# A change to a kernel

A Trainium2 kernel in Tile for eight cores. Each change is traced through the code before it is run; then its result is given, and at the end why.

## The inputs

From the reference program:

~~~python
kernel_name = 'mk_adj_resnorm_d4_adj_r2_1aa055'
~~~

The reference program's inputs, by name, type and shape, before any split over the cores:

~~~text
x: bfloat16 [8, 1024, 128]
adj: bfloat16 [8, 1024, 1024]
nodemask: bfloat16 [8, 1024]
L0_gnn_Wq: bfloat16 [128, 128]
L0_gnn_Wk: bfloat16 [128, 128]
L0_gnn_Wv: bfloat16 [128, 128]
L0_gnn_Wo: bfloat16 [128, 128]
L0_gnn_bo: bfloat16 [128]
L1_gnn_W_w: bfloat16 [128, 128]
L1_gnn_W_b: bfloat16 [128]
L1_gnn_a_w: bfloat16 [256]
L1_gnn_a_b: bfloat16 [1]
L2_gnn_W: bfloat16 [128, 128]
L2_gnn_bW: bfloat16 [128]
L2_gnn_wai: bfloat16 [1, 128]
L2_gnn_bai: bfloat16 [1]
L2_gnn_waj: bfloat16 [1, 128]
L2_gnn_baj: bfloat16 [1]
L3_gnn_W: bfloat16 [128, 128]
L3_gnn_b: bfloat16 [128]
~~~

## The kernel

This version passes the check below. Lines that stand in the diff are not repeated here, as marked.

~~~python
import contextlib
import concourse.bass as bass
from concourse import mybir
from concourse.libnrt import PhysicalAddress, get_dma_mask_from_physical, logical_to_physical_core_id
from concourse.masks import make_identity
BF = mybir.dt.bfloat16
F32 = mybir.dt.float32
ACT = mybir.ActivationFunctionType
OP = mybir.AluOpType
PSUM = bass.MemoryType.PSUM
EPS = 1e-5
def input_shard_spec():
    ax = ("core_a", "core_b", "hbm")
    return {
        "x": (ax, None, None),
        "adj": (ax, None, None),
        "nodemask": (ax, None),
    }
def kernel(tc, ins, outs):
    nc = tc.nc
    out = outs[0]
    NB = 8
    pe, dve, act, pool = nc.tensor, nc.vector, nc.scalar, nc.gpsimd
    QBS = [(0, 1), (1, 1), (2, 2), (4, 2), (6, 2)]
    with contextlib.ExitStack() as es:
        cst = es.enter_context(tc.tile_pool(name="cst", bufs=1))
        big = es.enter_context(tc.tile_pool(name="big", bufs=1))
        wk = es.enter_context(tc.tile_pool(name="wk", bufs=2))
        sm = es.enter_context(tc.tile_pool(name="sm", bufs=4))
        ep = es.enter_context(tc.tile_pool(name="ep", bufs=9))
# ... lines 31 to 43 stand in the diff
            return v.rearrange("p (a b) -> p a b", b=shape[2]) if len(shape) == 3 else v
# ... lines 45 to 50 stand in the diff
        wnames = ["L0_gnn_Wq", "L0_gnn_Wk", "L0_gnn_Wv", "L0_gnn_Wo", "L1_gnn_W_w", "L2_gnn_W", "L3_gnn_W"]
        act.dma_start(wn[1][:], ins[wnames[1]][:, :])
        act.dma_start(wn[0][:], ins[wnames[0]][:, :])
        act.preload_act_table_set("natural_log_exp_and_others")
        ident = cst.tile([128, 128], BF, name="ident")
        make_identity(nc, ident[:])
        cen = cst.tile([128, 128], BF, name="cen")
        pool.tensor_scalar(cen[:], ident[:], 1.0 / 128.0, None, op0=OP.subtract)
        av = ins["adj"][0, :, :].rearrange("(p b) j -> p b j", b=NB)
        an = [None] * NB
        for b0, nb in [(0, 1)]:
            t = big.tile([128, nb, 1024], BF, name=f"an{b0}")
            nc.sync.dma_start(t[:], av[:, b0:b0 + nb, :])
            for i in range(nb):
                an[b0 + i] = t[:, i, :]
        nc.sync.dma_start(wn[2][:], ins[wnames[2]][:, :])
        for b0, nb in [(1, 2), (3, 2), (5, 3)]:
            t = big.tile([128, nb, 1024], BF, name=f"an{b0}")
            nc.sync.dma_start(t[:], av[:, b0:b0 + nb, :])
            for i in range(nb):
                an[b0 + i] = t[:, i, :]
        for i in range(3, 7):
            nc.sync.dma_start(wn[i][:], ins[wnames[i]][:, :])
        cols = cst.tile([128, 8], BF, name="cols")
        nc.sync.dma_start(cols[:, 0:1], ins["L1_gnn_a_w"][128:256].unsqueeze(1))
        nc.sync.dma_start(cols[:, 1:2], ins["L2_gnn_wai"][0, :].unsqueeze(1))
        nc.sync.dma_start(cols[:, 2:3], ins["L2_gnn_waj"][0, :].unsqueeze(1))
        nc.sync.dma_start(cols[:, 3:4], ins["L2_gnn_bW"][:].unsqueeze(1))
        nc.sync.dma_start(cols[:, 4:5], ins["L2_gnn_bai"][:].partition_broadcast(128))
        nc.sync.dma_start(cols[:, 5:6], ins["L2_gnn_baj"][:].partition_broadcast(128))
        rows = cst.tile([1, 4, 128], BF, name="rows")
        for i, n in enumerate(["L0_gnn_bo", "L1_gnn_W_b", "L2_gnn_bW", "L3_gnn_b"]):
            nc.sync.dma_start(rows[:, i, :], ins[n][:].unsqueeze(0))
        pid = nc.sync.partition_id()
        nmask = cst.tile([128, NB], BF, name="nmask")
        nc.sync.dma_start(nmask[:], ins["nodemask"][0, :].rearrange("(p b) -> p b", b=NB))
        ones1 = cst.tile([1, 128], BF, name="ones1")
        dve.memset(ones1[:], 1.0)
        epst = cst.tile([128, 2], F32, name="epst")
        dve.memset(epst[:, 0:1], EPS)
        dve.memset(epst[:, 1:2], 1.0 + 1e-8)
        hmb = cst.tile([128, 8, 256], BF, name="hmb")
        hm = cst.tile([128, 8], F32, name="hm")
        dve.memset(hm[:], 1.0)
# ... lines 95 to 102 stand in the diff
        kT = [big.tile([128, 512], BF, name=f"kT{i}") for i in range(2)]
        qmp = tc.alloc_tile_pool(name="qmp", bufs=1)
        qm = [qmp.tile([128, 8, 128 * nb], BF, name=f"qm{i}") for i, (b0, nb) in enumerate(QBS)]
        vp = [big.tile([128, 4, 8, 17], BF, name=f"vp{i}") for i in range(2)]
        AT = big.tile([128, NB, 1024], BF, name="AT")
        WT = big.tile([128, NB, 1024], BF, name="WT")
        MT = big.tile([128, NB, 1024], BF, name="MT")
        hs = big.tile([128, NB, 129], F32, name="hs")
        y1 = big.tile([128, NB, 128], BF, name="y1")
        x1b = big.tile([128, NB, 128], F32, name="x1b")
        g1 = big.tile([128, NB, 130], BF, name="g1")
        bias_bc = cst.tile([128, 2, 128], F32, name="bias_bc")
        wTa = big.tile([128, 4, 132], BF, name="wTa")
        rowc = cst.tile([1, 3, 132], BF, name="rowc")
        def tr(ps_ap, in_ap):
            pe.transpose(ps_ap, in_ap, ident[:])
        def xTb(b):
            return xT[b // 4][:, (b % 4) * 128:(b % 4 + 1) * 128]
        def kTb(b):
            return kT[b // 4][:, (b % 4) * 128:(b % 4 + 1) * 128]
        psS = tc.alloc_tile_pool(name="psS", bufs=3, space=PSUM)
# ... lines 124 to 130 stand in the diff
        for b in range(4):
            tr(px0[:, b, :], x_nat[:, b, :])
# ... lines 133 to 139 stand in the diff
        qs0 = wk.tile([128, 256], BF, name="qs0", tag="qs")
        dve.tensor_copy(qs0[:, 0:128], pq[:])
        act.copy(kT[0][:, 0:128], pk[:, 0:128])
        for h in range(2):
            dve.tensor_tensor(out=qm[0][:, 4 * h:4 * h + 4, :], in0=hmb[:, 4 * h:4 * h + 4, 0:128], in1=qs0[:, 0:128].unsqueeze(1).to_broadcast([128, 4, 128]), op=OP.mult)
        pe.matmul(pk[:, 128:512], lhsT=wqk[:, 0, :], rhs=xT[0][:, 128:512], start=True, stop=True)
        act.copy(kT[0][:, 128:512], pk[:, 128:512])
        px1 = psS.tile([128, 4, 128], BF, name="px1", tag="s")
# ... lines 148 to 234 stand in the diff
            pool.tensor_tensor(out=cab[:, 1:2], in0=cols[:, 4:5], in1=cols[:, 5:6], op=OP.add)
# ... lines 236 to 281 stand in the diff
            for i in range(nb):
# ... lines 283 to 303 stand in the diff
                act.activation(ef[:, b0 + i:b0 + i + 1], src[i][:, 128:129], ACT.Exp, scale=rs1[:, b0 + i:b0 + i + 1])
            for i in range(nb):
# ... lines 306 to 320 stand in the diff
                for g in range(nb):
                    units.append((qi, b0, nb, kt, g))
        NU = len(units)
        sc, pt_, accs = {}, {}, {}
        def emit_qk(u):
            qi, b0, nb, kt, g = units[u]
            nh = 8 // nb
            s = psS.tile([128, nh, 128 * nb], F32, name="s", tag="s")
            for w in range(2):
                hh = nh // 2
                pe.matmul(s[:, hh * w:hh * (w + 1), :], lhsT=kTb(kt), rhs=qm[qi][:, g * nh + hh * w:g * nh + hh * (w + 1), :], start=True, stop=True)
            sc[u] = s
        def emit_exp(u):
            qi, b0, nb, kt, g = units[u]
            nh = 8 // nb
            e = ep.tile([128, nh, 128 * nb], BF, name="e", tag="e")
            act.activation(e[:], sc.pop(u)[:], ACT.Exp, scale=0.25)
            pt_[u] = e
        def emit_wt(u, eng):
            qi, b0, nb, kt, g = units[u]
            nh = 8 // nb
            e = pt_[u]
            p = pp.tile([128, nh, 128 * nb], BF, name="p", tag="p")
            eng.tensor_tensor(
                out=p[:], in0=e[:],
                in1=WT[:, kt, b0 * 128:(b0 + nb) * 128].unsqueeze(1).to_broadcast([128, nh, 128 * nb]), op=OP.mult)
            pt_[u] = p
        def emit_av(u):
            qi, b0, nb, kt, g = units[u]
            nh = 8 // nb
            if kt == 0 and g == 0:
                accs[qi] = psA.tile([128, 2, 8, 17], F32, name="acc", tag="acc")
            acc = accs[qi]
            p = pt_.pop(u)
            for hh in range(nh):
                for i in range(nb):
                    pe.matmul(
# ... lines 358 to 424 stand in the diff
        ini = cst.tile([1, 2, 130], BF, name="ini")
        dve.memset(ini[:], 0.0)
        dve.memset(ini[:, :, 128:129], 1e-30)
        def new_acc(name, init):
            t = [psL.tile([128, 2, 130], F32, name=f"{name}{g}", tag=f"pa{g}") for g in range(4)]
            for g in range(4):
                pe.matmul(t[g][:], lhsT=ones1[:], rhs=init, start=True, stop=False, skip_group_check=True)
            return t
        def agg(pa, c, w, lhs, rhs, stop):
            for b in range(8):
                pe.matmul(pa[b // 2][:, b % 2, 0:w], lhsT=lhs(c, b), rhs=rhs, start=False, stop=stop, skip_group_check=True)
        zin = cst.tile([1, 2, 130], BF, name="zin")
        dve.memset(zin[:], 0.0)
# ... lines 438 to 444 stand in the diff
        x2 = big.tile([128, NB, 128], BF, name="x2")
        y2 = big.tile([128, NB, 128], BF, name="y2")
        g2 = big.tile([128, NB, 130], BF, name="g2")
        dis = cst.tile([128, NB], F32, name="dis")
        G = big.tile([128, 1024], BF, name="G")
        Fp = cst.tile([128, NB], F32, name="Fp")
        H = cst.tile([128, NB], F32, name="H")
        rd1 = cst.tile([128, NB], F32, name="rd1")
        ss2 = cst.tile([128, NB], F32, name="ss2")
        rs2 = cst.tile([128, NB], F32, name="rs2")
        db = big.tile([128, NB, 128], F32, name="db")
        x2T = big.tile([128, NB, 128], BF, name="x2T")
        def square(src, acc_):
            junk = wk.tile([128, 128], BF, name="junk", tag="junk", bufs=4)
            act.activation(junk[:], src, ACT.Square, accum_out=acc_)
        for g in range(4):
            bs = slice(2 * g, 2 * g + 2)
            dve.reciprocal(rd1[:, bs], pa[g][:, :, 128])
            for b in (2 * g, 2 * g + 1):
                dve.scalar_tensor_tensor(out=y2[:, b, :], in0=pa[g][:, b % 2, 0:128], scalar=rd1[:, b:b + 1], in1=x1b[:, b, :], op0=OP.mult, op1=OP.add)
                square(y2[:, b, :], ss2[:, b:b + 1])
            act.activation(rs2[:, bs], ss2[:, bs], ACT.Ln, scale=1.0 / 128.0, bias=epst[:, 0:1])
            act.activation(rs2[:, bs], rs2[:, bs], ACT.Exp, scale=-0.5)
            for b in (2 * g, 2 * g + 1):
                dve.tensor_scalar(x2[:, b, :], y2[:, b, :], rs2[:, b:b + 1], None, op0=OP.mult)
            pt = psL.tile([128, 2, 128], BF, name="pt", tag=f"x{g % 2}")
            for i in range(2):
                tr(pt[:, i, :], x2[:, 2 * g + i, :])
            dve.tensor_copy(x2T[:, bs, :], pt[:])
            if g % 2:
                pg = psA.tile([128, 512], F32, name="pg", tag="acc")
                pe.matmul(pg[:], lhsT=va[:], rhs=x2T[:, 2 * g - 2:2 * g + 2, :], start=True, stop=True)
# ... lines 477 to 483 stand in the diff
                act.activation(H[:, b:b + 1], pz[:, 128:129], ACT.Exp, scale=0.8)
                if i == 0:
                    act.activation(g2[:, b, 0:128], pz[:, 0:128], ACT.Copy, scale=Fp[:, b:b + 1])
                else:
                    dve.tensor_scalar(g2[:, b, 0:128], pz[:, 0:128], Fp[:, b:b + 1], None, op0=OP.mult)
            pool.tensor_copy(g2[:, bs, 128], Fp[:, bs])
        nH = cst.tile([128, NB], F32, name="nH")
        g2h = big.tile([128, NB, 130], BF, name="g2h")
        RELU = {1: pool, 2: dve, 4: pool, 5: dve, 7: dve}
        for c in RELU:
            pool.tensor_scalar(nH[:, c:c + 1], H[:, c:c + 1], -1.0, None, op0=OP.mult)
        for c in RELU:
            pool.tensor_scalar(g2h[:, c, 0:129], g2[:, c, 0:129], H[:, c:c + 1], None, op0=OP.mult)
        pa2 = new_acc("pb", ini[:])
        for c in range(8):
            t2 = ep.tile([128, 1024], BF, name="t2", tag="e")
            if c in RELU:
                act.activation(t2[:], G[:], ACT.Relu, bias=nH[:, c:c + 1])
            else:
                dve.tensor_scalar(t2[:], G[:], H[:, c:c + 1], None, op0=OP.max)
            p2 = pp.tile([128, 1024], BF, name="p2", tag="p")
            RELU.get(c, dve).tensor_tensor(out=p2[:], in0=t2[:], in1=MT[:, c, :], op=OP.mult)
            if c in RELU:
                agg(pa2, c, 129, lambda c, b: MT[:, c, b * 128:(b + 1) * 128], g2h[:, c, 0:129], False)
            agg(pa2, c, 129, lambda c, b: p2[:, b * 128:(b + 1) * 128], g2[:, c, 0:129], c == 7)
        for g in range(4):
            bs = slice(2 * g, 2 * g + 2)
            act.activation(dis[:, bs], pa[g][:, :, 129], ACT.Ln, bias=epst[:, 1:2])
        act.activation(dis[:], dis[:], ACT.Exp, scale=-0.5)
        for b in range(NB):
            pool.tensor_scalar(db[:, b, :], bias_bc[:, 1, :], dis[:, b:b + 1], None, op0=OP.mult)
        x3 = big.tile([128, NB, 128], BF, name="x3")
        y3 = big.tile([128, NB, 128], BF, name="y3")
        g3 = big.tile([128, NB, 128], BF, name="g3")
        ss3 = cst.tile([128, NB], F32, name="ss3")
        rs3 = cst.tile([128, NB], F32, name="rs3")
        rd3 = cst.tile([128, NB], F32, name="rd3")
        dr3 = cst.tile([128, NB], F32, name="dr3")
        mdis = cst.tile([128, NB], F32, name="mdis")
        y3T = big.tile([128, NB, 128], BF, name="y3T")
        pool.tensor_tensor(out=mdis[:], in0=dis[:], in1=nmask[:], op=OP.mult)
        for g in range(4):
            bs = slice(2 * g, 2 * g + 2)
            dve.reciprocal(rd3[:, bs], pa2[g][:, :, 128])
            for b in (2 * g, 2 * g + 1):
                dve.scalar_tensor_tensor(out=y3[:, b, :], in0=pa2[g][:, b % 2, 0:128], scalar=rd3[:, b:b + 1], in1=x2[:, b, :], op0=OP.mult, op1=OP.add)
                square(y3[:, b, :], ss3[:, b:b + 1])
            pt = psL.tile([128, 2, 128], BF, name="pt", tag=f"x{g % 2}")
            for i in range(2):
                tr(pt[:, i, :], y3[:, 2 * g + i, :])
# ... lines 534 to 540 stand in the diff
            for b in (2 * g, 2 * g + 1):
                dve.scalar_tensor_tensor(out=g3[:, b, :], in0=pz[:, b % 2, :], scalar=dr3[:, b:b + 1], in1=db[:, b, :], op0=OP.mult, op1=OP.add)
                pool.tensor_scalar(x3[:, b, :], y3[:, b, :], rs3[:, b:b + 1], None, op0=OP.mult)
        x4 = [big.tile([128, 2, 128], BF, name=f"x4{g}") for g in range(4)]
        qmp.release()
        evp = es.enter_context(tc.tile_pool(name="evp", bufs=1))
        ev = [evp.tile([128, 7, 256], BF, name=f"ev{g}") for g in range(4)]
        ov = out[:, :, :].rearrange("r (p b) f -> p r (b f)", b=NB)
        y4 = big.tile([128, NB, 128], BF, name="y4")
        st4 = cst.tile([128, NB, 6], F32, name="st4")
        mv4 = cst.tile([128, NB, 2], F32, name="mv4")
        rs4 = cst.tile([128, NB], F32, name="rs4")
        with tc.collective(replica_groups=[list(range(8))], shared_outs=[e[:] for e in ev], sems=4) as cc:
            pa3 = new_acc("pc", zin[:])
            for c in range(8):
                agg(pa3, c, 128, ATb, g3[:, c, :], False)
                pe.matmul(pa3[c // 2][:, c % 2, 0:128], lhsT=ident[:], rhs=g3[:, c, :], start=False, stop=(c == 7), skip_group_check=True)
            for g in range(4):
                bs = slice(2 * g, 2 * g + 2)
                for b in (2 * g, 2 * g + 1):
                    rl = wk.tile([128, 128], BF, name="rl", tag="rl", bufs=4)
                    act.activation(rl[:], pa3[g][:, b % 2, 0:128], ACT.Relu, scale=mdis[:, b:b + 1])
                    dve.tensor_tensor(out=y4[:, b, :], in0=rl[:], in1=x3[:, b, :], op=OP.add)
                    dve.bn_stats(out=st4[:, b, :], in_=y4[:, b, :])
                    dve.bn_aggr(out=mv4[:, b, :], in_=st4[:, b, :])
                act.activation(rs4[:, bs], mv4[:, bs, 1], ACT.Ln, bias=epst[:, 0:1])
                act.activation(rs4[:, bs], rs4[:, bs], ACT.Exp, scale=-0.5)
                for b in (2 * g, 2 * g + 1):
                    dve.tensor_scalar(x4[g][:, b % 2, :], y4[:, b, :], mv4[:, b, 0:1], rs4[:, b:b + 1], op0=OP.subtract, op1=OP.mult)
                for arm in tc.SwitchCoreId([mybir.EngineType.Pool], n=128):
                    rank = arm.logical % 8
                    phys = [logical_to_physical_core_id(arm.logical - rank + q, arm.node_id_4, trn_type="TRN2") for q in range(8)]
                    masks = [get_dma_mask_from_physical(phys[q], phys[0]) for q in range(8)]
                    if rank:
                        pa_ = PhysicalAddress.from_phys(phys[0])
                        cc.remote_dma(ev[g][:, rank - 1, :], x4[g][:].rearrange("p b f -> p (b f)"), remote_sem=cc.sems[g],
                                      pid=pa_.pnc, routing_id=pa_.rid, dma_engine_mask=masks[rank])
                    else:
                        if g == 0:
                            cc.wait_entry_barrier(synchronizes=[])
                        cc.wait_inc(cc.sems[g], sum(bin(m).count("1") for m in masks[1:]), acquire=[ev[g][:]])
                with tc.If(pid == 0):
                    nc.sync.dma_start(ov[:, 0, g * 256:(g + 1) * 256], x4[g][:].rearrange("p b f -> p (b f)"))
                    nc.sync.dma_start(ov[:, 1:8, g * 256:(g + 1) * 256], ev[g][:])
~~~

## The check

Each version is built for the chip and then run in the instruction-level simulator with its race detector on. The run must end, and the outputs must be finite and agree with the reference within bounds. A version can fail by a data race, a semaphore race, a deadlock, NaN or inf, wrong values, a read of memory that it has not written, or a refusal by the build. The simulator fills memory that was never written with NaN and refuses most reads of bytes that still belong to an earlier tile. Tile gives a tile its slot at its first write; tiles of one tag take their slots in the order in which the code first writes them, while other ready work may be reordered; a deadlock over slots is found when the kernel is built. The race detector takes semaphore waits and drains, with what follows from them, as order. Queue order serves between TensorE's matmuls and transposes, except in the row-tile case below; on another engine it does not order a compute instruction's write after an earlier compute instruction's read, whatever the distance. It also counts as data races, when nothing orders them, two engines on one PSUM bank and 32-partition quadrant, reads included; two matmuls from different row tiles of one tiling mode into one bank and quadrant; and two Pool instructions in which different Q7 cores both read or both write the same 16 partitions, the cores being counted from each operand's start partition. A wait on an engine's compute instruction covers its earlier compute instructions. Most reads of SBUF or PSUM bytes last written under another tensor's name are refused, padding included.

## Change 1, to the kernel above

~~~diff
--- before.py
+++ after.py
@@ -31,13 +31,11 @@
         pp = es.enter_context(tc.tile_pool(name="pp", bufs=9))
         psM = es.enter_context(tc.tile_pool(name="psM", bufs=1, space=PSUM))
         mbank = psM.tile([128, 2, 256], F32, name="mbank", tag="m")
-        turn = [0]
-        def half(shape, dt):
-            turn[0] ^= 1
-            v = mbank[:, turn[0], :]
+        def half(lane, shape, dt):
             n = 1
             for d in shape[1:]:
                 n *= d
+            v = mbank[:, lane, :]
             if dt is not F32:
                 v = v.bitcast(dt)
             v = v[:, 0:n]
@@ -45,6 +43,8 @@
         psA = es.enter_context(tc.tile_pool(name="psA", bufs=1, space=PSUM))
         ms = contextlib.ExitStack()
         ms.enter_context(tc.manual_schedule())
+        wrm = cst.tile([128, 512], BF, name="wrm")
+        dve.memset(wrm[:], 0.0)
         x_nat = big.tile([128, NB, 128], BF, name="x_nat")
         nc.sync.dma_start(x_nat[:], ins["x"][0, :, :].rearrange("(p b) f -> p b f", b=NB))
         wn = [big.tile([128, 128], BF, name=f"wn{i}") for i in range(7)]
@@ -95,8 +95,6 @@
         pool.affine_select(out=hm[:], in_=hm[:], pattern=[[-16, 8]], compare_op=OP.is_ge, fill=0.0, base=0, channel_multiplier=1)
         pool.affine_select(out=hm[:], in_=hm[:], pattern=[[16, 8]], compare_op=OP.is_ge, fill=0.0, base=15, channel_multiplier=-1)
         dve.tensor_copy(hmb[:], hm[:].unsqueeze(2).to_broadcast([128, 8, 256]))
-        wrm = cst.tile([128, 512], BF, name="wrm")
-        dve.memset(wrm[:], 0.0)
         xT = [big.tile([128, 512], BF, name=f"xT{i}") for i in range(2)]
         wT = [big.tile([128, 132], BF, name=f"wT{i}") for i in range(7)]
         wqk = big.tile([128, 2, 128], BF, name="wqk")
@@ -124,7 +122,7 @@
         pwm = psS.tile([128, 512], F32, name="pwm", tag="s")
         for _ in range(7):
             pe.matmul(pwm[:], lhsT=wrm[:, 0:128], rhs=wrm[:], start=True, stop=True)
-        pw = half([128, 2, 128], BF)
+        pw = half(0, [128, 2, 128], BF)
         tr(pw[:, 0, :], wn[1][:])
         tr(pw[:, 1, :], wn[0][:])
         px0 = psA.tile([128, 4, 128], BF, name="px0", tag="acc")
@@ -133,7 +131,7 @@
         dve.tensor_copy(wqk[:], pw[:])
         dve.tensor_copy(xT[0][:, 0:128], px0[:, 0, :])
         act.copy(xT[0][:, 128:512], px0[:, 1:4, :].rearrange("p b f -> p (b f)"))
-        pq = half([128, 128], F32)
+        pq = half(1, [128, 128], F32)
         pe.matmul(pq[:], lhsT=wqk[:, 1, :], rhs=xTb(0), start=True, stop=True)
         pk = psS.tile([128, 512], F32, name="pk", tag="s")
         pe.matmul(pk[:, 0:128], lhsT=wqk[:, 0, :], rhs=xTb(0), start=True, stop=True)
@@ -148,87 +146,84 @@
         for b in range(4):
             tr(px1[:, b, :], x_nat[:, 4 + b, :])
         dve.tensor_copy(xT[1][:], px1[:].rearrange("p b f -> p (b f)"))
-        def at_block(b, eng=None):
+        def at_block(ln, b, eng=None):
             for hf in range(2):
-                pt = half([128, 4, 128], BF)
+                yield "P"
+                pt = half(ln, [128, 4, 128], BF)
                 for c in range(4):
                     tr(pt[:, c, :], an[b][:, 4 * hf + c:1024:8])
-                yield
+                yield "D"
                 dve.tensor_copy(AT[:, 4 * hf:4 * hf + 4, b * 128:(b + 1) * 128], pt[:])
                 if hf:
                     dve.tensor_scalar(WT[:, :, b * 128:(b + 1) * 128], AT[:, :, b * 128:(b + 1) * 128], 1e-6, None, op0=OP.add)
-                yield
             if eng is None:
-                yield
+                yield "D"
             (eng or dve).tensor_scalar(MT[:, :, b * 128:(b + 1) * 128], AT[:, :, b * 128:(b + 1) * 128], 0.0, None, op0=OP.is_gt)
-            if eng is None:
-                yield
-        def q_block(qi):
+        def q_block(ln, qi):
             b0, nb = QBS[qi]
-            pq = half([128, 256], F32)
+            yield "P"
+            pq = half(ln, [128, 256], F32)
             for i in range(nb):
                 pe.matmul(pq[:, i * 128:(i + 1) * 128], lhsT=wqk[:, 1, :], rhs=xTb(b0 + i), start=True, stop=True)
-            yield
+            yield "D"
             qs = wk.tile([128, 256], BF, name="qs", tag="qs")
             dve.tensor_copy(qs[:, 0:128 * nb], pq[:, 0:128 * nb])
-            yield
-            yield
+            yield "D"
             dve.tensor_tensor(out=qm[qi][:], in0=hmb[:, :, 0:128 * nb], in1=qs[:, 0:128 * nb].unsqueeze(1).to_broadcast([128, 8, 128 * nb]), op=OP.mult)
-            yield
-        def k_half1():
+        def k_half1(ln):
             for hf in range(2):
-                pk = half([128, 256], F32)
+                yield "P"
+                pk = half(ln, [128, 256], F32)
                 pe.matmul(pk[:], lhsT=wqk[:, 0, :], rhs=xT[1][:, hf * 256:(hf + 1) * 256], start=True, stop=True)
-                yield
+                yield "D"
                 dve.tensor_copy(kT[1][:, hf * 256:(hf + 1) * 256], pk[:])
-                yield
-        def v_quarter(q):
+        def v_quarter(ln, q):
             if q == 0:
+                yield "P"
                 pool.memset(vp[0][:, :, :, 16:17], 1.0)
                 pool.memset(vp[1][:, :, :, 16:17], 1.0)
-                pw = half([128, 128], BF)
+                pw = half(ln, [128, 128], BF)
                 tr(pw[:], wn[2][:])
-                yield
+                yield "D"
                 dve.tensor_copy(wT[2][:, 0:128], pw[:])
-                yield
             hf, o = q // 2, 2 * (q % 2)
-            pv = half([128, 2, 128], F32)
+            yield "P"
+            pv = half(ln, [128, 2, 128], F32)
             for b in range(2):
                 pe.matmul(pv[:, b, :], lhsT=xT[hf][:, (o + b) * 128:(o + b + 1) * 128], rhs=wT[2][:, 0:128], start=True, stop=True)
-            yield
+            yield "D"
             dve.tensor_copy(vp[hf][:, o:o + 2, :, 0:16], pv[:].rearrange("p b (h d) -> p b h d", d=16))
-            yield
         wai_bc = cst.tile([128, 128], BF, name="wai_bc")
         bw_bc = cst.tile([128, 128], BF, name="bw_bc")
         wsum = cst.tile([128, 1], BF, name="wsum")
         va = cst.tile([128, 128], BF, name="va")
         cab = cst.tile([128, 2], F32, name="cab")
-        def weights_a():
+        def weights(ln):
             for o in (0, 2):
-                pw2 = half([128, 2, 128], F32)
+                yield "P"
+                pw2 = half(ln, [128, 2, 128], F32)
                 for i in range(2):
                     pe.matmul(pw2[:, i, :], lhsT=wn[3 + o + i][:], rhs=(cen if o + i < 3 else ident)[:], start=True, stop=True)
-                yield
+                yield "D"
                 dve.tensor_copy(wTa[:, o:o + 2, 0:128], pw2[:])
-                if not o:
-                    yield
-            pool.tensor_copy(wai_bc[:], cols[:, 1:2].to_broadcast([128, 128]))
-            pool.tensor_copy(bw_bc[:], cols[:, 3:4].to_broadcast([128, 128]))
-            pool.tensor_tensor(out=wsum[:], in0=cols[:, 1:2], in1=cols[:, 2:3], op=OP.add)
+            yield "D"
+            dve.tensor_copy(wai_bc[:], cols[:, 1:2].to_broadcast([128, 128]))
+            dve.tensor_copy(bw_bc[:], cols[:, 3:4].to_broadcast([128, 128]))
+            dve.tensor_tensor(out=wsum[:], in0=cols[:, 1:2], in1=cols[:, 2:3], op=OP.add)
             rsum = cst.tile([1, 3], F32, name="rsum")
             dve.tensor_reduce(out=rsum[:], in_=rows[:, 0:3, :], axis=mybir.AxisListType.X, op=OP.add)
-            pool.tensor_scalar(rsum[:], rsum[:], 1.0 / 128.0, None, op0=OP.mult)
-            pool.memset(rowc[:], 0.0)
+            yield "D"
+            dve.tensor_scalar(rsum[:], rsum[:], 1.0 / 128.0, None, op0=OP.mult)
+            dve.memset(rowc[:], 0.0)
             for i in range(3):
-                pool.tensor_scalar(rowc[:, i, 0:128], rows[:, i, :], rsum[:, i:i + 1], None, op0=OP.subtract)
-            yield
-        def weights_b():
-            pr = half([128, 136], F32)
+                dve.tensor_scalar(rowc[:, i, 0:128], rows[:, i, :], rsum[:, i:i + 1], None, op0=OP.subtract)
+            yield "P"
+            pr = half(ln, [128, 136], F32)
             pe.matmul(pr[:, 132:133], lhsT=wn[4][:], rhs=cols[:, 0:1], start=True, stop=True)
             pe.matmul(pr[:, 133:134], lhsT=wn[5][:], rhs=cols[:, 2:3], start=True, stop=True)
             pe.matmul(pr[:, 0:128], lhsT=wn[5][:], rhs=wai_bc[:], start=True, stop=True)
             pe.matmul(pr[:, 128:129], lhsT=bw_bc[:], rhs=wsum[:], start=True, stop=True)
-            yield
+            yield "D"
             dve.tensor_copy(wTa[:, 1:3, 128], pr[:, 132:134])
             dve.tensor_copy(va[:], pr[:, 0:128])
             dve.tensor_copy(cab[:, 0:1], pr[:, 128:129])
@@ -236,46 +231,48 @@
             pool.tensor_tensor(out=cab[:, 1:2], in0=cab[:, 1:2], in1=cab[:, 0:1], op=OP.add)
             pool.tensor_scalar(cab[:, 1:2], cab[:, 1:2], -0.8, None, op0=OP.mult)
             pool.memset(g1[:, :, 129:130], 1.0)
-            yield
-            pb = half([128, 2, 128], F32)
+            yield "P"
+            pb = half(ln, [128, 2, 128], F32)
             pe.matmul(pb[:, 0, :], lhsT=ones1[:], rhs=rowc[:, 1, 0:128], start=True, stop=True)
             pe.matmul(pb[:, 1, :], lhsT=ones1[:], rhs=rows[:, 3, :], start=True, stop=True)
-            yield
+            yield "D"
             dve.tensor_copy(bias_bc[:], pb[:])
-            yield
         st1 = cst.tile([128, NB, 6], F32, name="st1")
         rs1 = cst.tile([128, NB], F32, name="rs1")
         ef = cst.tile([128, NB], F32, name="ef")
-        def post0(qi, acc):
+        def post0(ln, qi, acc):
             b0, nb = QBS[qi]
             bs = slice(b0, b0 + nb)
+            last = qi == len(QBS) - 1
+            yield "D"
             r = sm.tile([128, 2, 8], F32, name="r", tag="r")
             dve.reciprocal(r[:, 0:nb, :], acc[:, 0:nb, :, 16])
             at = wk.tile([128, 2, 8, 16], BF, name="at", tag="at")
             dve.tensor_tensor(
                 out=at[:, 0:nb].rearrange("p a h d -> p (a h) d"), in0=acc[:, 0:nb, :, 0:16].rearrange("p a h d -> p (a h) d"),
                 in1=r[:, 0:nb].rearrange("p a h -> p (a h)").unsqueeze(2).to_broadcast([128, nb * 8, 16]), op=OP.mult)
-            yield
-            yield
-            pt2 = half([128, 2, 128], BF)
+            yield "D"
+            yield "D"
+            yield "P"
+            pt2 = half(ln, [128, 2, 128], BF)
             for i in range(nb):
                 tr(pt2[:, i, :], at[:, i, :, :].rearrange("p h d -> p (h d)"))
-            yield
+            yield "D"
             atT = wk.tile([128, 2, 128], BF, name="atT", tag="atT")
             dve.tensor_copy(atT[:, 0:nb], pt2[:, 0:nb])
-            yield
-            po = half([128, 2, 128], F32)
+            yield "P"
+            po = half(ln, [128, 2, 128], F32)
             for i in range(nb):
                 pe.matmul(po[:, i, :], lhsT=xTb(b0 + i), rhs=cen[:], start=True, stop=False)
                 pe.matmul(po[:, i, :], lhsT=ones1[:], rhs=rowc[:, 0, 0:128], start=False, stop=False)
                 pe.matmul(po[:, i, :], lhsT=atT[:, i, :], rhs=wTa[:, 0, 0:128], start=False, stop=True)
-            yield
+            yield "D"
             dve.tensor_copy(y1[:, bs, :], po[:, 0:nb])
-            yield
-            pt3 = half([128, 2, 128], BF)
+            yield "P"
+            pt3 = half(ln, [128, 2, 128], BF)
             for i in range(nb):
                 tr(pt3[:, i, :], y1[:, b0 + i, :])
-            yield
+            yield "D"
             yT = wk.tile([128, 2, 128], BF, name="yT", tag="yT")
             dve.tensor_copy(yT[:, 0:nb], pt3[:, 0:nb])
             mv = sm.tile([128, 2, 2], F32, name="mv", tag="mv")
@@ -283,21 +280,24 @@
                 dve.bn_stats(out=st1[:, b0 + i, :], in_=y1[:, b0 + i, :])
             for i in range(nb):
                 dve.bn_aggr(out=mv[:, i, :], in_=st1[:, b0 + i, :])
-            yield
-            last = qi == len(QBS) - 1
             src = []
-            for i in range(nb):
-                ph = half([128, 129], F32)
-                pe.matmul(ph[:], lhsT=yT[:, i, :], rhs=wTa[:, 1, 0:129], start=True, stop=True)
-                src.append(ph[:])
-                if not last:
-                    yield
+            if last:
+                yield "P"
+                ph = psA.tile([128, 2, 129], F32, name="ph", tag="acc")
+                for i in range(nb):
+                    pe.matmul(ph[:, i, :], lhsT=yT[:, i, :], rhs=wTa[:, 1, 0:129], start=True, stop=True)
+                    src.append(ph[:, i, :])
+            else:
+                for i in range(nb):
+                    yield "P"
+                    ph = half(ln, [128, 129], F32)
+                    pe.matmul(ph[:], lhsT=yT[:, i, :], rhs=wTa[:, 1, 0:129], start=True, stop=True)
+                    yield "D"
                     dve.tensor_copy(hs[:, b0 + i, :], ph[:])
-                    src[i] = hs[:, b0 + i, :]
-                    yield
-            if not last:
-                yield
-                yield
+                    src.append(hs[:, b0 + i, :])
+                yield "A"
+                yield "A"
+            yield "A"
             act.activation(rs1[:, bs], mv[:, 0:nb, 1], ACT.Ln, bias=epst[:, 0:1])
             act.activation(rs1[:, bs], rs1[:, bs], ACT.Exp, scale=-0.5)
             for i in range(nb):
@@ -306,15 +306,17 @@
                 b = b0 + i
                 pool.tensor_scalar(x1b[:, b, :], y1[:, b, :], rs1[:, b:b + 1], None, op0=OP.mult)
                 pool.tensor_tensor(out=x1b[:, b, :], in0=x1b[:, b, :], in1=bias_bc[:, 0, :], op=OP.add)
-            yield
             if not last:
-                yield
-                yield
+                yield "A"
+                yield "A"
+            yield "D"
             for i in range(nb):
                 b = b0 + i
                 dve.tensor_scalar(g1[:, b, 0:128], src[i][:, 0:128], rs1[:, b:b + 1], ef[:, b:b + 1], op0=OP.mult, op1=OP.mult)
-            (pool if not last else act).__getattribute__("tensor_copy" if not last else "copy")(g1[:, bs, 128], ef[:, bs])
-            yield
+            if last:
+                act.copy(g1[:, bs, 128], ef[:, bs])
+            else:
+                pool.tensor_copy(g1[:, bs, 128], ef[:, bs])
         units = []
         for qi, (b0, nb) in enumerate(QBS):
             for kt in range(8):
@@ -358,67 +360,84 @@
                         acc[:, i, g * nh + hh, :], lhsT=p[:, hh, i * 128:(i + 1) * 128],
                         rhs=vp[kt // 4][:, kt % 4, g * nh + hh, :],
                         start=(kt == 0 and g == 0 and hh == 0 and i == 0), stop=(kt == 7), skip_group_check=True)
-        bg = []
-        cur = []
-        def add(deadline, steps, gen):
-            bg.append([deadline, steps, gen])
-            bg.sort(key=lambda t: t[0])
-        def step_bg():
-            while cur or bg:
-                if not cur:
-                    cur.append(bg.pop(0))
-                try:
-                    next(cur[0][2])
-                    cur[0][1] -= 1
+        class Lane:
+            def __init__(self):
+                self.todo, self.cur, self.kind, self.deadline = [], None, None, None
+            def add(self, begin, deadline, gen):
+                self.todo.append((begin, deadline, gen))
+            def load(self, u):
+                if self.cur is None and self.todo and self.todo[0][0] <= u:
+                    _, self.deadline, self.cur = self.todo.pop(0)
+                    self.kind = next(self.cur)
+                return self.cur is not None
+            def step(self, u, kinds):
+                if self.load(u) and self.kind in kinds:
+                    try:
+                        self.kind = next(self.cur)
+                    except StopIteration:
+                        self.cur = None
                     return True
-                except StopIteration:
-                    cur.pop()
-            return False
-        def backlog():
-            return sum(max(t[1], 0) for t in cur + bg)
-        add(0, 4, at_block(0, pool))
-        add(2, 4, k_half1())
-        add(5, 4, q_block(1))
-        add(6, 4, v_quarter(0))
-        add(8, 2, v_quarter(1))
-        add(9, 4, at_block(1, pool))
-        add(10, 2, v_quarter(2))
-        add(12, 2, v_quarter(3))
-        start = {7: [(14, 4, lambda: q_block(2)), (16, 4, lambda: at_block(2, pool)), (17, 4, lambda: at_block(3, pool)),
-                     (19, 4, weights_a), (20, 4, weights_b)],
-                 17: [(30, 4, lambda: q_block(3)), (32, 6, lambda: at_block(4)), (33, 6, lambda: at_block(5))],
-                 33: [(46, 4, lambda: q_block(4)), (48, 6, lambda: at_block(6)), (49, 6, lambda: at_block(7))]}
-        post_deadline = {0: 28, 1: 38, 2: 56, 3: 70}
+                return False
+            def force(self, u):
+                while (self.cur is not None and self.deadline <= u) or (self.cur is None and self.todo and self.todo[0][1] <= u):
+                    self.step(10 ** 6, "PDA")
+            def drain(self):
+                while self.cur is not None or self.todo:
+                    self.step(10 ** 6, "PDA")
+        LA, LB = Lane(), Lane()
+        LA.add(-1, 0, at_block(0, 0, pool))
+        LA.add(-1, 5, q_block(0, 1))
+        LA.add(0, 9, at_block(0, 1, pool))
+        LA.add(6, 13, q_block(0, 2))
+        LA.add(8, 16, at_block(0, 2, pool))
+        LA.add(9, 17, at_block(0, 3))
+        LA.add(11, 24, weights(0))
+        LA.add(18, 29, q_block(0, 3))
+        LA.add(20, 32, at_block(0, 4))
+        LA.add(24, 33, at_block(0, 5))
+        LA.add(34, 45, q_block(0, 4))
+        LA.add(36, 48, at_block(0, 6))
+        LA.add(41, 49, at_block(0, 7))
+        LB.add(-1, 2, k_half1(1))
+        for q in range(4):
+            LB.add(-1, 6 + 2 * q, v_quarter(1, q))
         ALAG = 6
         for u in range(3):
             emit_qk(u)
-        for _ in range(3):
-            step_bg()
+        for _ in range(2):
+            for k in "PD":
+                LA.step(-1, k)
+                LB.step(-1, k)
         for u in range(NU + ALAG):
-            for d, n, f in start.get(u, ()):
-                add(d, n, f())
-            while any(t[0] <= u for t in cur + bg) and step_bg():
-                pass
+            LA.force(u)
+            LB.force(u)
             if u < NU:
                 emit_exp(u)
             if u and u + 2 < NU:
                 emit_qk(u + 2)
-            step_bg()
+            LA.step(u, "P")
+            LB.step(u, "P")
             if 0 <= u - 1 < NU:
                 emit_wt(u - 1, pool if (u % 3 == 1 and 4 < u < NU - 6) else dve)
-            step_bg()
-            if backlog() > 14:
-                step_bg()
+            LA.step(u, "D")
+            LB.step(u, "DA")
+            if u < 8:
+                for k in "PD":
+                    LA.step(u, k)
+                    LB.step(u, k)
             if 0 <= u - ALAG < NU:
                 ua = u - ALAG
                 emit_av(ua)
                 qi, b0, nb, kt, g = units[ua]
                 if kt == 7 and g == nb - 1 and qi < len(QBS) - 1:
-                    pg_ = post0(qi, accs[qi])
+                    pg_ = post0(1, qi, accs[qi])
+                    if qi == 0:
+                        LA.force(24)
                     next(pg_)
-                    add(post_deadline[qi], 14 + 3 * nb, pg_)
-        while step_bg():
-            pass
+                    next(pg_)
+                    LB.add(u, 200, pg_)
+        LA.drain()
+        LB.drain()
         ms.close()
         psS.release()
         psL = es.enter_context(tc.tile_pool(name="psL", bufs=1, space=PSUM))
@@ -438,7 +457,7 @@
         def ATb(c, b):
             return AT[:, c, b * 128:(b + 1) * 128]
         pa = new_acc("pa", zin[:])
-        for _ in post0(len(QBS) - 1, accs[len(QBS) - 1]):
+        for _ in post0(1, len(QBS) - 1, accs[len(QBS) - 1]):
             pass
         for c in range(8):
             agg(pa, c, 130, ATb, g1[:, c, :], c == 7)
@@ -477,7 +496,7 @@
                 act.activation(G[:, (g // 2) * 512:(g // 2 + 1) * 512], pg[:], ACT.Exp, scale=-0.8, bias=cab[:, 1:2])
             for i in range(2):
                 b = 2 * g + i
-                pz = half([128, 129], F32)
+                pz = half(i, [128, 129], F32)
                 pe.matmul(pz[:], lhsT=ones1[:], rhs=rowc[:, 2, 0:129], start=True, stop=False)
                 pe.matmul(pz[:], lhsT=x2T[:, b, :], rhs=wTa[:, 2, 0:129], start=False, stop=True)
                 act.activation(Fp[:, b:b + 1], pz[:, 128:129], ACT.Exp, scale=0.2)
@@ -534,7 +553,7 @@
             act.copy(y3T[:, bs, :], pt[:])
             act.activation(rs3[:, bs], ss3[:, bs], ACT.Ln, scale=1.0 / 128.0, bias=epst[:, 0:1])
             act.activation(rs3[:, bs], rs3[:, bs], ACT.Exp, scale=-0.5)
-            pz = half([128, 2, 128], F32) if g % 2 else psA.tile([128, 2, 128], F32, name="pz", tag="acc")
+            pz = half(0, [128, 2, 128], F32) if g % 2 else psA.tile([128, 2, 128], F32, name="pz", tag="acc")
             for i in range(2):
                 pe.matmul(pz[:, i, :], lhsT=y3T[:, 2 * g + i, :], rhs=wTa[:, 3, 0:128], start=True, stop=True)
             dve.tensor_tensor(out=dr3[:, bs], in0=dis[:, bs], in1=rs3[:, bs], op=OP.mult)
~~~

### Trace

1. Hunks in order.
 - `half` takes an explicit `lane` instead of toggling `turn`. It still returns a view of the one bank `mbank` [128,2,256] F32.
 - `wrm` and its memset move earlier.
 - `pw` uses lane 0 and `pq` uses lane 1.
 - The generators (`at_block`, `q_block`, `k_half1`, `v_quarter`, a merged `weights`) take a lane and yield "P" or "D". Several Pool instructions in `weights` move to DVE.
 - `post0` takes a lane, and its last call puts `ph` in `psA` tag "acc".
 - Two `Lane` objects replace `bg`/`cur`. `post0` is stepped twice by hand before it is queued.
 - The late `pz` views use lanes `i` and 0.

2. Do all views fit a half? `[128, 4, 128]` BF is 512 × 2 = 1024 bytes and a half is 256 × 4 = 1024. `[128, 136]` F32 is 544 bytes, and `[128, 2, 128]` F32 is 1024. The bitcast precedes the slice to `n`. Every printed call passes a lane, and `turn` has no remaining user.

3. Can a view be overwritten in its lane before its reader is emitted? Each generator follows its "P" write with a "D" read before its next "P", and a lane holds one `cur` until StopIteration. The prologue's `pw` (lane 0) is read by `dve.tensor_copy(wqk[:], pw[:])`, and `pq` (lane 1) by the `qs0` copy, before any lane starts. All views belong to the tile `mbank`, so Tile orders each write after the earlier reads. The two lanes share a bank, so PE writing lane 0 could meet DVE reading lane 1; Tile serializes two engines on one bank of one tensor. That closes collisions.

4. Can a `start=True` in one lane clear the other lane's open sum? The Trainium skill's PSUM page says `first_mm` clears bits over the whole bank on the quadrants written. The groups with `start=False` are `po` and the late `pz`. In `po` the three matmuls per `i` are emitted in one step without a yield, so no other lane enters. When `i=1` starts, `i=0` is finished and its data stays. The late `pz` pairs are emitted whole, one after another, on alternating halves for i = 0, 1; PE queue order keeps pair 0 ahead of pair 1. No open group is cut in the order as written.

5. Are all inputs emitted before their uses? `force(u)` runs first in each trip.
 - `kT[1]` is first used by unit 4, emitted at u=2; `k_half1` has deadline 2.
 - `qm[1]` is used by unit 8 at u=6, deadline 5. `qm[2]` is used by unit 16 at u=14, deadline 13. `qm[3]` is used at u=30, deadline 29, and `qm[4]` at u=46, deadline 45.
 - `WT` block 0 is read by `emit_wt(0)` at u=1, deadline 0. Block 1 is read at u=9, deadline 9. Blocks 2 and 3 are read at u=17, deadlines 16 and 17. Blocks 4 and 5 are read at u=33, deadlines 32 and 33. Blocks 6 and 7 are read at u=49, deadlines 48 and 49.
 - `vp` quarter q serves kt 2q and 2q+1, read at u = 6, 8, 10, 12, with deadlines 6 + 2q.
 Deadlines increase within each lane, so a due item never hides behind a later head.

6. Does the lane machinery terminate? Every generator yields before it ends, so `next` in `load` cannot raise. `force` steps with u = 10**6 and all kinds, so it always advances. "A" occurs only in `post0`, which sits in LB, stepped with "DA". `drain` empties both lanes before `ms.close()`.

7. `weights` before `post0(0)`: qi=0 ends at ua=7, u=13, where `LA.force(24)` completes everything up to deadline 24, which is `weights`. The next head has deadline 29 and stops the loop. So `wTa`, `rowc`, `bias_bc`, `va` and `g1[:, :, 129:130]` are written before `po` and `ph` use them. `rowc` is zeroed in full, then columns 0:128 are written, so the later read of `rowc[:, 2, 0:129]` finds column 128.

8. Slot of "acc" with bufs=1: the next accumulator's first write waits for the `acc` reads. The first `next(pg_)` stops at the opening "D"; the second runs the reciprocal and the multiply, which are the only reads of `acc`. Both precede the next `emit_av`. The third `next`, inside `load`, only reaches the next idle yield, so nothing is skipped.

9. Tags of bufs=2: `at` is first written at u = 13, 21, 37 and 53. The third needs the first to be transposed by u=37. LB takes post0(0) at about u=14; the "P" reading `at` comes a few steps later, well before 37. The fourth needs `at` of qi=1, whose generator starts in the twenties and is past its transposes by 53. `atT` and `yT` are written and read in sequence within one lane. No slot cycle appears.

10. The last `post0`: `ph` [128,2,129] F32 is 1032 bytes, within a bank. Its slot is that of `accs[4]`, whose reads come earlier in the same generator. The two matmuls write disjoint columns, each complete, so the second start clears bits only. ACT then reads column 128 and DVE columns 0:128 of one bank; Tile orders them. `pg` takes the slot later. Bank count: psM 1, psA 1, psL `pa0`–`pa3` plus `x0`, `x1` = 6, total 8.

11. The moved DVE instructions in `weights`: copies from broadcast `cols`, an add into `wsum`, the multiply of `rsum`, the memset of `rowc`, and a scalar subtract with `rsum` F32 on one partition all use SBUF operands starting at partition 0. None is a Pool-only form. The `rsum` chain is same-engine write then read, which the Trainium skill's VectorE page warns needs a wait; Tile generates it from the tracked access. `wrm` is memset before the warm-up matmuls, under its own name.

12. `at_block(0, 3)` now does its `MT` compare on DVE after an extra yield; `MT` is first read after the drain. `hs` is filled before `src` reads it for qi < 4, and `ph` serves qi = 4.

13. Weighing: no step found an unordered access, an unwritten read or a slot cycle. The riskiest new access is the two lanes interleaving in one bank around `po`; it closes because its three matmuls are issued without a yield and Tile serializes the engines on `mbank`. The forecast is a pass, with residual doubt about the freely scheduled part after `ms.close()`.

Verdict before the run: it passes the check (chance of passing: 85 in 100).

### Result

The version passed the check.

## Why change 1 passed

A near version deadlocked:

~~~text
concourse.bass_interp.DeadlockException: Deadlock detected!
Tile acc_702 (needed by I-703, InstMatmult from kernel.py::358) is waiting for a slot of tag 'acc' (without tag= or offset=, a tile's tag is its name) of pool 'psA' (bufs=1); all of that tag's slots are held by acc_547.
If the tiles on a line above must be live at the same time, raise bufs= for their tag or give some of them another tag.
Core 0, ins I-704, InstMatmult from kernel.py::358 deadlocked waiting for instruction I-703, InstMatmult from kernel.py::358 to start in instruction I-704
[cut]
~~~

From that version to this one:

~~~diff
--- before.py
+++ after.py
@@ -252,4 +252,5 @@
                 out=at[:, 0:nb].rearrange("p a h d -> p (a h) d"), in0=acc[:, 0:nb, :, 0:16].rearrange("p a h d -> p (a h) d"),
                 in1=r[:, 0:nb].rearrange("p a h -> p (a h)").unsqueeze(2).to_broadcast([128, nb * 8, 16]), op=OP.mult)
+            yield "D"
             yield "D"
             yield "P"
@@ -433,7 +434,7 @@
                     if qi == 0:
                         LA.force(24)
+                    next(pg_)
+                    next(pg_)
                     LB.add(u, 200, pg_)
-                    LB.step(u, "D")
-                    LB.step(u, "D")
         LA.drain()
         LB.drain()
~~~

The place most likely to break is the single slot of tag "acc": `psA` has bufs=1, and `emit_av` asks for a new `acc` when `kt == 0 and g == 0`. Under `tc.manual_schedule()` it is enough that the old accumulator's only readers, the `dve.reciprocal` and multiply in `post0`, are emitted before that. The two `next(pg_)` calls do it: the first stops at the opening `yield "D"`, the second emits both reads. They run whatever lane LB is doing.

The near version queued the generator, then called `LB.step(u, "D")` twice. `step` moves only LB's current generator, and only when its kind matches. Group 1 ends at ua=15, u=21. By hand count, `post0(0)`, queued at u=13, is then still current and at an "A", so both steps return False. At u=22 the new accumulator's first matmul comes before the old one's reads. That fits the message: `acc_702` is "waiting for a slot of tag 'acc'" held by `acc_547`. The message names no group; the lane code puts it at group 1 to 2, since at u=13 LB is free (`v_quarter` deadlines end at 12) and at u=21 it is not.

The rule, from the message and the code order: with one slot under `tc.manual_schedule()`, emit before the next tile's first write all reads of the old tile that would otherwise wait, by data or in their engine's order, for that write or for work queued behind it.

On a chip. No chip run of this version is shown, and a pass in the simulator leaves that open.

The trace in hindsight. The forecast was right. Step 8 decided it: the two hand-run `next(pg_)` calls emit the only reads of `acc` before the next `emit_av`, and the near version's deadlock shows that this is the real risk. Step 5 is false in "Deadlines increase within each lane": LB's are 2, 6, 8, 10, 12, then 200 for all four queued `post0` generators. Only others with 200 stand behind those, so its conclusion holds. Step 4's "PE queue order keeps pair 0 ahead of pair 1" holds after `ms.close()` too: both pairs write the one bank of the tile `mbank`, and Tile keeps such matmuls in queue order. Step 4's list of groups with `start=False` is complete only for `mbank`: `emit_av` and `agg` also issue such matmuls, into `acc` and the `psL` accumulators, which lie in other banks, so its conclusion stands. Step 9 leaves out the fifth `at`, written after `LB.drain()`. The other counts, including u = 13, 21, 37, 53, check out.

To carry over. When hand-scheduled work is moved into lanes, check that the reads freeing a bufs=1 slot are emitted unconditionally before the next tile of that tag, not through a step that does nothing while its lane is occupied by other work.
